# A change to a kernel

A Trainium2 kernel in Tile for eight cores. Each change is traced through the code before it is run; then its result is given, and at the end why.

## The inputs

The reference program's inputs, by name, type and shape, before any split over the cores:

~~~text
L0_attn_x: bfloat16 [4, 1024, 128]
L0_attn_ln_g: bfloat16 [128]
L0_attn_ln_b: bfloat16 [128]
L0_attn_Wq: bfloat16 [128, 128]
L0_attn_bq: bfloat16 [128]
L0_attn_Wk: bfloat16 [128, 128]
L0_attn_bk: bfloat16 [128]
L0_attn_Wv: bfloat16 [128, 128]
L0_attn_bv: bfloat16 [128]
L0_ffn_g_shared: bfloat16 [128]
L0_ffn_W1_s: bfloat16 [2, 128, 512]
L0_ffn_b1_s: bfloat16 [2, 512]
L0_ffn_W2_s: bfloat16 [2, 512, 128]
L0_ffn_b2_s: bfloat16 [2, 128]
L0_ffn_g_routed: bfloat16 [128]
L0_ffn_W1_r: bfloat16 [8, 128, 512]
L0_ffn_b1_r: bfloat16 [8, 512]
L0_ffn_W2_r: bfloat16 [8, 512, 128]
L0_ffn_b2_r: bfloat16 [8, 128]
L0_ffn_centroids: bfloat16 [128, 8]
~~~

## The kernel

This version passes the check below.

~~~python
import concourse.bass as bass
from concourse import mybir
from concourse.masks import make_identity
F32 = mybir.dt.float32
FR = mybir.dt.float32r
BF16 = mybir.dt.bfloat16
I32 = mybir.dt.int32
U32 = mybir.dt.uint32
ALU = mybir.AluOpType
AF = mybir.ActivationFunctionType
AX = mybir.AxisListType
G = 4
SCALE = 1.0 / (8.0 ** 0.5)
L_LO, L_HI = 2.0 ** -60, 2.0 ** 100
EPS = 1e-5
RMS_EPS = 1.1920928955078125e-07
E_CONST = 2.718281828459045
def input_shard_spec():
    return {"L0_attn_x": (("core_a", "core_b"), None, None)}
def flat(ap):
    return ap.rearrange("p a b -> p (a b)")
def kernel(tc, ins, outs):
    nc = tc.nc
    with (
        tc.sbuf_pool(name="const", bufs=1) as cp,
        tc.sbuf_pool(name="work", bufs=1) as wp,
        tc.psum_pool(name="ps", bufs=1) as pp,
    ):
        with tc.manual_schedule():
            _body(tc, nc, ins, outs[0], cp, wp, pp)
def _body(tc, nc, ins, out, cp, wp, pp):
    x = ins["L0_attn_x"][0]
    pid = nc.partition_id()
    half = pid & 1
    DV, PO, AC, PE = nc.vector, nc.gpsimd, nc.scalar, nc.tensor
    x_sb = cp.tile([128, 8, 128], BF16, name="x_sb")
    xo_sb = cp.tile([128, 4, 128], BF16, name="xo_sb")
    wq_raw = cp.tile([128, 128], BF16, name="wq_raw")
    wk_raw = cp.tile([128, 128], BF16, name="wk_raw")
    wv = cp.tile([128, 128], BF16, name="wv")
    brow_raw = cp.tile([1, 2, 128], BF16, name="brow_raw")
    colb = cp.tile([128, 4], BF16, name="colb")
    g0b = cp.tile([128, 2], BF16, name="g0b")
    bv_bc = cp.tile([128, 128], BF16, name="bv_bc")
    w1 = cp.tile([128, 10, 512], BF16, name="w1")
    w1z = cp.tile([128, 10, 512], BF16, name="w1z")
    w1p = cp.tile([128, 10, 512], BF16, name="w1p")
    w2 = cp.tile([128, 10, 4, 128], BF16, name="w2")
    b2 = cp.tile([10, 128], BF16, name="b2")
    cent_b = cp.tile([128, 8], BF16, name="cent_b")
    xr = x.rearrange("(t p) d -> p t d", p=128)
    nc.sync.dma_start(out=x_sb[:, 0:4, :], in_=xr[:, 0:4, :])
    nc.scalar.dma_start(out=x_sb[:, 4:8, :], in_=xr[:, 4:8, :])
    AC.preload_act_table_set("natural_log_exp_and_others")
    sy = nc.sync.dma_start
    sy(out=wk_raw[:], in_=ins["L0_attn_Wk"][:, :])
    sy(out=wq_raw[:], in_=ins["L0_attn_Wq"][:, :])
    sy(out=colb[:, 0:1], in_=ins["L0_attn_ln_g"][:, None])
    sy(out=colb[:, 1:2], in_=ins["L0_attn_ln_b"][:, None])
    sy(out=brow_raw[:, 0, :], in_=ins["L0_attn_bq"][None, :])
    sy(out=brow_raw[:, 1, :], in_=ins["L0_attn_bk"][None, :])
    sy(out=wv[:], in_=ins["L0_attn_Wv"][:, :])
    sy(out=bv_bc[:], in_=ins["L0_attn_bv"][None, :].broadcast_to([128, 128]))
    sy(out=colb[:, 2:3], in_=ins["L0_ffn_g_shared"][:, None])
    sy(out=colb[:, 3:4], in_=ins["L0_ffn_g_routed"][:, None])
    sy(out=g0b[:, 0:1], in_=ins["L0_ffn_g_shared"][None, 0:1].broadcast_to([128, 1]))
    sy(out=g0b[:, 1:2], in_=ins["L0_ffn_g_routed"][None, 0:1].broadcast_to([128, 1]))
    for nm, lo, hi in (("s", 0, 2), ("r", 2, 10)):
        a = ins["L0_ffn_W1_" + nm]
        sy(out=w1[:, lo:hi, :], in_=a.rearrange("e c h -> c e h"))
        sy(out=w1z[:, lo:hi, :], in_=a.rearrange("e c h -> c e h")[0:1, :, :].broadcast_to([128, hi - lo, 512]))
    sy(
        out=xo_sb[:],
        in_=x[bass.ds(half * 512, 512), :].rearrange("(t p) d -> p t d", p=128),
    )
    sy(out=w2[:, 0:2, :, :], in_=ins["L0_ffn_W2_s"].rearrange("e (a p) c -> p e a c", p=128))
    sy(out=w2[:, 2:10, :, :], in_=ins["L0_ffn_W2_r"].rearrange("e (a p) c -> p e a c", p=128))
    sy(out=b2[0:8, :], in_=ins["L0_ffn_b2_r"][:, :])
    sy(out=b2[8:10, :], in_=ins["L0_ffn_b2_s"][:, :])
    sy(out=cent_b[:], in_=ins["L0_ffn_centroids"][:, :])
    idb = cp.tile([128, 128], BF16, name="idb")
    idf = cp.tile([128, 128], F32, name="idf")
    idr = cp.tile([128, 128], FR, name="idr")
    wqp = cp.tile([128, 16, 32], FR, name="wqp")
    wkp = cp.tile([128, 16, 32], FR, name="wkp")
    wvr = cp.tile([128, 128], FR, name="wvr")
    brow = cp.tile([1, 2, 16, 32], BF16, name="brow")
    ones = cp.tile([1, 2], BF16, name="ones")
    col = cp.tile([128, 4], F32, name="col")
    g0f = cp.tile([128, 2], F32, name="g0f")
    qkb = cp.tile([128, 2, 4], F32, name="qkb")
    vaug = cp.tile([128, 8, 16, 32], BF16, name="vaug")
    lall = cp.tile([128, 2, 4, 2, 4], F32, name="lall")
    iota8 = cp.tile([128, 2, 8], F32, name="iota8")
    iota8i = cp.tile([128, 2, 8], I32, name="iota8i")
    expc = cp.tile([128, 16], F32, name="expc")
    mhalf = cp.tile([128, 2], F32, name="mhalf")
    ones2 = cp.tile([128, 2], F32, name="ones2")
    qp = cp.tile([128, G, 512], FR, name="qp")
    kp = cp.tile([128, G, 1024], FR, name="kp")
    xnT = cp.tile([128, 1024], FR, name="xnT")
    y_tok = cp.tile([128, 4, 128], F32, name="y_tok")
    flag = cp.tile([1, 1], I32, name="flag")
    DV.memset(ones[:], 1.0)
    DV.memset(brow[:], 0.0)
    DV.memset(brow[:, 1, :, 8:9], 1.0)
    make_identity(nc, idb[:])
    PO.memset(wkp[:].bitcast(F32), 0.0)
    PO.memset(wqp[:].bitcast(F32), 0.0)
    make_identity(nc, idf[:])
    PO.memset(vaug[:, :, :, 9:32], 0.0)
    PO.memset(vaug[:, :, :, 8:9], 1.0)
    PO.memset(expc[:], E_CONST)
    PO.memset(ones2[:], 1.0)
    PO.memset(mhalf[:], -0.5)
    PO.iota(iota8i[:], pattern=[[0, 2], [1, 8]], base=0, channel_multiplier=0)
    PO.tensor_copy(iota8[:], iota8i[:])
    z = wp.tile([128, 8, 128], FR, name="z")
    st1 = wp.tile([128, 8, 6], F32, name="st1")
    mv1 = wp.tile([128, 8, 2], F32, name="mv1")
    r1 = wp.tile([128, 8], F32, name="r1")
    nmr = wp.tile([128, 8], F32, name="nmr")
    for hh in range(2):
        sl = slice(4 * hh, 4 * hh + 4)
        for t in range(4 * hh, 4 * hh + 4):
            DV.bn_stats(st1[:, t, :], x_sb[:, t, :])
        for t in range(4 * hh, 4 * hh + 4):
            DV.bn_aggr(mv1[:, t, :], st1[:, t, :])
        DV.tensor_scalar(r1[:, sl], mv1[:, sl, 1], 1.0 + EPS, EPS * EPS, ALU.mult, ALU.add)
        AC.activation(r1[:, sl], r1[:, sl], AF.Ln)
        AC.activation(r1[:, sl], r1[:, sl], AF.Exp, scale=-0.5)
        if hh == 0:
            DV.tensor_copy(idr[:], idb[:])
            DV.tensor_copy(wkp[:, :, 0:8], wk_raw[:].rearrange("p (h d) -> p h d", d=8))
            DV.scalar_tensor_tensor(nmr[:, 0:4], mv1[:, 0:4, 0], -1.0, r1[:, 0:4], ALU.mult, ALU.mult)
    for t in range(4):
        AC.activation(z[:, t, :], x_sb[:, t, :], AF.Identity, scale=r1[:, t : t + 1], bias=nmr[:, t : t + 1])
    DV.tensor_copy(wqp[:, :, 0:8], wq_raw[:].rearrange("p (h d) -> p h d", d=8))
    for t in range(4, 8):
        DV.tensor_scalar(z[:, t, :], x_sb[:, t, :], mv1[:, t, 0:1], r1[:, t : t + 1], ALU.subtract, ALU.mult)
    DV.tensor_copy(col[:, 0:2], colb[:, 0:2])
    for i in (1, 0):
        DV.tensor_copy(brow[:, i, :, 0:8], brow_raw[:, i, :].rearrange("p (h d) -> p h d", d=8))
    def stile():
        return pp.tile([128, 3, 512], F32, name="s", tag="s", bufs=2)
    def mtile(dt=F32):
        return pp.tile([128, 512 * 4 // mybir.dt.size(dt)], dt, name="m", tag="m", bufs=1)
    def ytile():
        return pp.tile([128, 512], F32, name="y", tag="y", bufs=1)
    tx = stile()
    for t in range(8):
        PE.matmul(tx[:, t // 4, (t % 4) * 128 : (t % 4) * 128 + 128], lhsT=z[:, t, :], rhs=idr[:], start=True, stop=True)
    AC.activation(xnT[:, 0:512], tx[:, 0, :], AF.Identity, scale=col[:, 0:1], bias=col[:, 1:2])
    DV.tensor_scalar(xnT[:, 512:1024], tx[:, 1, :], col[:, 0:1], col[:, 1:2], ALU.mult, ALU.add)
    bq = mtile()
    for i in range(2):
        for g in range(G):
            c = 2 * (4 * i + g)
            PE.matmul(bq[:, c : c + 2], lhsT=flat(brow[:, i, 4 * g : 4 * g + 4, :]), rhs=ones[:], start=True, stop=True)
    DV.tensor_copy(
        qkb[:].rearrange("p i g -> p (i g)"), bq[:, 0:16].rearrange("p (k two) -> p k two", two=2)[:, :, 0]
    )
    def project(ps, g, i, lo, n, eng):
        wpad = (wqp, wkp)[i]
        dst = (qp, kp)[i][:, g, lo : lo + n]
        rhs = xnT[:, bass.ds(half * 512 + lo, n)] if i == 0 else xnT[:, lo : lo + n]
        PE.matmul(ps, lhsT=flat(wpad[:, 4 * g : 4 * g + 4, :]), rhs=rhs, start=True, stop=True)
        b = qkb[:, i, g : g + 1]
        if eng is AC:
            AC.activation(dst, ps, AF.Identity, bias=b)
        else:
            DV.tensor_scalar(dst, ps, b, None, ALU.add)
    def values(k):
        vp = mtile()
        for u in range(4):
            t = 4 * k + u
            PE.matmul(vp[:, u * 128 : u * 128 + 128], lhsT=xnT[:, t * 128 : t * 128 + 128], rhs=wvr[:], start=True, stop=True)
        for u in range(0, 4, 2):
            t = 4 * k + u
            DV.tensor_tensor(
                vaug[:, t : t + 2, :, 0:8],
                vp[:, u * 128 : u * 128 + 256].rearrange("p (u h d) -> p u h d", u=2, d=8),
                bv_bc[:].rearrange("p (h d) -> p h d", d=8).unsqueeze(1).broadcast_to([128, 2, 16, 8]),
                ALU.add,
            )
    items = [(hf, g, k, j) for hf in range(2) for g in range(G) for k in range(4) for j in range(4)]
    steps = []
    for hf in range(2):
        own = items[64 * hf : 64 * hf + 64]
        steps += [own[i : i + 3] for i in range(0, 64, 3)]
    NA = len(steps) // 2
    NS = len(steps)
    ptile = {}
    yt = {}
    def scores(i):
        s = stile()
        n = len(steps[i])
        for u in range(2):
            for c, (hf, g, k, j) in enumerate(steps[i]):
                kt = 2 * k + u
                PE.matmul(
                    s[:, c, u * 256 : u * 256 + 256],
                    lhsT=kp[32 * j : 32 * j + 32, g, kt * 128 : kt * 128 + 128],
                    rhs=qp[32 * j : 32 * j + 32, g, hf * 256 : hf * 256 + 256],
                    start=True,
                    stop=True,
                    tile_position=(32 * j, 0),
                )
        p = wp.tile([128, 3, 512], BF16, name="p", tag="p", bufs=5)
        AC.activation(p[:, :n, :], s[:, :n, :], AF.Exp, scale=SCALE)
        for c, it in enumerate(steps[i]):
            ptile[it] = (i, p, c)
    def av(batch):
        for u in range(2):
            for it in batch:
                hf, g, k, j = it
                _, p, c = ptile[it]
                kt = 2 * k + u
                if kt == 0 and j == 0:
                    yt[hf, g] = ytile()
                PE.matmul(
                    yt[hf, g][32 * j : 32 * j + 32, 0:256],
                    lhsT=vaug[:, kt, 4 * g + j, :],
                    rhs=p[:, c, u * 256 : u * 256 + 256],
                    start=(kt == 0),
                    stop=(kt == 7),
                    tile_position=(0, 32 * j),
                )
    def finish_a(hf, g):
        yT = wp.tile([128, 256], F32, name="yT", tag="yT", bufs=2)
        DV.tensor_copy(yT[:], yt[hf, g][:, 0:256])
        yt[hf, g] = yT
    def finish_b(hf, g):
        yT = yt[hf, g]
        tp = mtile()
        for t in range(2):
            PE.transpose(tp[:, t * 128 : t * 128 + 128], yT[:, t * 128 : t * 128 + 128], idf[:])
        tv = tp[:, 0:256].rearrange("p (t j r) -> p t j r", t=2, r=32)
        lv = lall[:, hf, g, :, :]
        rc = wp.tile([128, 2, 4], F32, name="rc", tag="rc", bufs=2)
        DV.reciprocal(rc[:], tv[:, :, :, 8])
        dst = y_tok[:, 2 * hf : 2 * hf + 2, 32 * g : 32 * g + 32]
        DV.tensor_tensor(
            dst.rearrange("p t (j d) -> p t j d", d=8),
            tv[:, :, :, 0:8],
            rc[:].unsqueeze(3).broadcast_to([128, 2, 4, 8]),
            ALU.mult,
        )
        DV.tensor_copy(lv, tv[:, :, :, 8])
        DV.tensor_tensor(dst, dst, xo_sb[:, 2 * hf : 2 * hf + 2, 32 * g : 32 * g + 32], ALU.add)
    def verdict():
        lf = lall[:].rearrange("p a b c d -> p (a b c d)")
        m = wp.tile([128, 64], F32, name="gm")
        mn = wp.tile([128, 1], F32, name="gmn")
        DV.tensor_single_scalar(m[:], lf, L_LO, ALU.is_ge)
        DV.scalar_tensor_tensor(m[:], lf, L_HI, m[:], ALU.is_le, ALU.mult)
        DV.tensor_reduce(mn[:], m[:], AX.X, ALU.min)
        tot = mtile()
        PE.matmul(tot[0:1, 0:2], lhsT=mn[:], rhs=ones2[:], start=True, stop=True)
        DV.tensor_single_scalar(flag[:], tot[0:1, 0:1], 127.5, ALU.is_ge)
    g0w = [False]
    def fold(e):
        k = 0 if e < 2 else 1
        if not g0w[0]:
            g0w[0] = True
            DV.tensor_copy(col[:, 2:4], colb[:, 2:4])
            DV.tensor_copy(g0f[:], g0b[:])
        DV.tensor_scalar(w1z[:, e, :], w1z[:, e, :], g0f[:, k : k + 1], None, ALU.mult)
        DV.scalar_tensor_tensor(
            w1p[:, e, :], w1[:, e, :], col[:, 2 + k : 3 + k], w1z[:, e, :], ALU.mult, ALU.subtract
        )
        if e == 9:
            sy(out=w1p[0:1, 0:2, :], in_=ins["L0_ffn_b1_s"][None, :, :])
            sy(out=w1p[0:1, 2:10, :], in_=ins["L0_ffn_b1_r"][None, :, :])
    def row_max():
        mx = wp.tile([128, 4, 16], F32, name="mx")
        for t in range(4):
            for h in range(16):
                g, j = h // 4, h % 4
                s = stile()
                for c in range(2):
                    PE.matmul(
                        s[:, c, :],
                        lhsT=qp[32 * j : 32 * j + 32, g, t * 128 : t * 128 + 128],
                        rhs=kp[32 * j : 32 * j + 32, g, c * 512 : c * 512 + 512],
                        start=True, stop=True, tile_position=(32 * j, 0),
                    )
                DV.tensor_reduce(mx[:, t, h : h + 1], s[:, 0:2, :], AX.XY, ALU.max, negate=True)
        aug = wp.tile([128, 4, 16, 32], F32, name="aug")
        DV.memset(aug[:], 0.0)
        DV.tensor_copy(aug[:, :, :, 8], mx[:])
        for t in range(4):
            for g in range(G):
                a = mtile()
                PE.transpose(a[:, 0:128], flat(aug[:, t, 4 * g : 4 * g + 4, :]), idf[:])
                d = qp[:, g, t * 128 : t * 128 + 128]
                DV.tensor_tensor(d, d, a[:, 0:128], ALU.add)
    mv2 = wp.tile([128, 4, 2], F32, name="mv2")
    rr = wp.tile([128, 2, 2, 2], F32, name="rr")
    rrv = wp.tile([128, 2, 2, 2], F32, name="rrv")
    un = wp.tile([128, 4, 128], F32, name="un")
    uhT = wp.tile([128, 512], BF16, name="uhT")
    ulT = wp.tile([128, 512], BF16, name="ulT")
    u1T = wp.tile([128, 512], BF16, name="u1T")
    gt = wp.tile([128, 4, 8], F32, name="gt")
    gT = wp.tile([10, 512], BF16, name="gT")
    acc = wp.tile([128, 4, 128], F32, name="acc")
    ob = wp.tile([128, 4, 128], BF16, name="ob")
    hA = wp.tile([128, 10, 4, 256], BF16, name="hA")
    def ln2(hf):
        st = wp.tile([128, 2, 6], F32, name="st2", tag="st2", bufs=2)
        for t in range(2):
            DV.bn_stats(st[:, t, :], y_tok[:, 2 * hf + t, :])
        for t in range(2):
            DV.bn_aggr(mv2[:, 2 * hf + t, :], st[:, t, :])
        var = mv2[:, 2 * hf : 2 * hf + 2, 1]
        DV.tensor_scalar(rrv[:, hf, 1, :], var, 1.0 + RMS_EPS, RMS_EPS * EPS, ALU.mult, ALU.add)
        DV.tensor_scalar(rrv[:, hf, 0, :], var, EPS, None, ALU.add)
        PO.tensor_tensor(rr[:, hf, 1, :], rrv[:, hf, 1, :], mhalf[:], ALU.pow)
        for t in range(2):
            tt = 2 * hf + t
            DV.tensor_scalar(
                un[:, tt, :], y_tok[:, tt, :], mv2[:, tt, 0:1], rr[:, hf, 1, t : t + 1], ALU.subtract, ALU.mult
            )
        PO.tensor_tensor(rr[:, hf, 0, :], rrv[:, hf, 0, :], mhalf[:], ALU.pow)
    def u_transpose(hf):
        up = mtile()
        for t in range(2):
            PE.transpose(up[:, t * 128 : t * 128 + 128], un[:, 2 * hf + t, :], idf[:])
        hs = slice(256 * hf, 256 * hf + 256)
        DV.tensor_copy(uhT[:, hs], up[:, 0:256])
        DV.tensor_copy(u1T[:, hs], uhT[:, hs])
        DV.memset(u1T[0:1, hs], 1.0)
        DV.tensor_tensor(ulT[:, hs], up[:, 0:256], uhT[:, hs], ALU.subtract)
    def router(hf):
        lgt = mtile()
        lg = lgt[:, 0:16].rearrange("p (t e) -> p t e", e=8)
        for t in range(2):
            ts = slice((2 * hf + t) * 128, (2 * hf + t) * 128 + 128)
            PE.matmul(lg[:, t, :], lhsT=uhT[:, ts], rhs=cent_b[:], start=True, stop=False)
            PE.matmul(lg[:, t, :], lhsT=ulT[:, ts], rhs=cent_b[:], start=False, stop=True)
        def w(name, shape, dt=F32):
            return wp.tile(shape, dt, name=name, tag=name, bufs=2)
        r2i = w("r2i", [128, 2])
        DV.reciprocal(r2i[:], rr[:, hf, 1, :])
        DV.scalar_tensor_tensor(r2i[:], r2i[:], -1.0, rr[:, hf, 0, :], ALU.mult, ALU.mult)
        sc = w("sc", [128, 2, 8])
        DV.tensor_tensor(sc[:], lg, r2i[:].unsqueeze(2).broadcast_to([128, 2, 8]), ALU.mult)
        PO.tensor_tensor(sc[:], expc[:].rearrange("p (t e) -> p t e", e=8), sc[:], ALU.pow)
        DV.tensor_scalar(sc[:], sc[:], 1.0, None, ALU.add)
        DV.reciprocal(sc[:], sc[:])
        ssum = w("ssum", [128, 2])
        DV.tensor_reduce(ssum[:], sc[:], AX.X, ALU.add)
        DV.reciprocal(ssum[:], ssum[:])
        m8 = w("m8", [128, 2, 8])
        i8 = w("i8", [128, 2, 8], U32)
        for t in range(2):
            DV.max(m8[:, t, :], sc[:, t, :])
        for t in range(2):
            DV.max_index(i8[:, t, :], m8[:, t, :], sc[:, t, :])
        i2 = w("i2", [128, 2, 2])
        DV.tensor_copy(i2[:], i8[:, :, 0:2])
        ma = w("ma", [128, 2, 8])
        mb = w("mb", [128, 2, 8])
        DV.tensor_tensor(ma[:], iota8[:], i2[:, :, 0:1].broadcast_to([128, 2, 8]), ALU.is_equal)
        DV.tensor_tensor(mb[:], iota8[:], i2[:, :, 1:2].broadcast_to([128, 2, 8]), ALU.is_equal)
        DV.tensor_tensor(ma[:], ma[:], mb[:], ALU.add)
        gth = gt[:, 2 * hf : 2 * hf + 2, :]
        DV.tensor_tensor(sc[:], sc[:], ssum[:].unsqueeze(2).broadcast_to([128, 2, 8]), ALU.mult)
        DV.tensor_tensor(gth, sc[:], ma[:], ALU.mult)
        gb = w("gb", [128, 2, 10], BF16)
        DV.memset(gb[:], 1.0)
        DV.tensor_copy(gb[:, :, 0:8], gth)
        gp = mtile(BF16)
        for t in range(2):
            PE.transpose(gp[0:10, t * 128 : t * 128 + 128], gb[:, t, :], idb[:])
        DV.tensor_copy(gT[:, 256 * hf : 256 * hf + 256], gp[0:10, 0:256])
    def residual(hf):
        for t in range(2 * hf, 2 * hf + 2):
            DV.tensor_scalar(
                acc[:, t, :], y_tok[:, t, :], mv2[:, t, 0:1], rr[:, hf, 0, t - 2 * hf : t - 2 * hf + 1],
                ALU.subtract, ALU.mult,
            )
        tt = slice(2 * hf, 2 * hf + 2)
        DV.tensor_tensor(acc[:, tt, :], acc[:, tt, :], y_tok[:, tt, :], ALU.add)
    def up_a(e, a):
        hp = mtile()
        for u in range(2):
            PE.matmul(
                hp[:, u * 256 : u * 256 + 256], lhsT=w1p[:, e, (a + u) * 128 : (a + u) * 128 + 128], rhs=u1T[:, 0:256],
                start=True, stop=True,
            )
        DV.tensor_copy(hA[:, e, a : a + 2, :], hp[:].rearrange("p (u t) -> p u t", u=2))
    oflip = [0]
    def otile():
        oflip[0] ^= 1
        return mtile() if oflip[0] else ytile()
    def shared_mm(ov, h, t):
        for e in (0, 1):
            for a in range(4):
                PE.matmul(ov, lhsT=h(e, a), rhs=w2[:, e, a, :], start=(e == 0 and a == 0), stop=False)
        PE.matmul(ov, lhsT=gT[:, t * 128 : t * 128 + 128], rhs=b2[:], start=False, stop=True)
    def routed_mm(ov, h, e):
        for a in range(4):
            PE.matmul(ov, lhsT=h(e, a), rhs=w2[:, e, a, :], start=(a == 0), stop=(a == 3))
    def combine(ov, e, t):
        dst = ob if e == 9 else acc
        DV.scalar_tensor_tensor(dst[:, t, :], ov, gt[:, t, e - 2 : e - 1], acc[:, t, :], ALU.mult, ALU.add)
    pj = stile()
    project(pj[:, 0, :], 0, 1, 0, 512, DV)
    project(pj[:, 2, :], 0, 0, 0, 512, AC)
    project(pj[:, 1, :], 0, 1, 512, 512, DV)
    DV.tensor_copy(wvr[:], wv[:])
    EG = 7
    hTA = [cp.tile([128, 4, 256], BF16, name=f"hTA{e}") for e in range(10)]
    def front(first):
        tasks = {}
        def at(i, f):
            tasks.setdefault(i, []).append(f)
        if first:
            at(0, lambda: values(0))
            at(1, lambda: values(1))
            for n, (g, i, lo) in enumerate([(g, i, lo) for g in range(1, G) for i, lo in ((0, 0), (1, 0), (1, 512))]):
                at(2 + n + (n // 3), lambda g=g, i=i, lo=lo: project(mtile()[:], g, i, lo, 512, DV))
            for e in range(10):
                at(4 + e * 3 // 2, lambda e=e: fold(e))
        b0 = NA + 3
        at(b0, lambda: ln2(0))
        at(b0 + 1, lambda: u_transpose(0))
        ups = [(e, a) for e in range(EG) for a in (0, 2)]
        for n, (e, a) in enumerate(ups):
            at(b0 + 2 + n, lambda e=e, a=a: up_a(e, a))
        at(b0 + 3, lambda: router(0))
        at(b0 + 6, lambda: residual(0))
        queue = []
        fin = []
        def avs(i, most):
            done = 0
            batch = []
            while queue and ptile[queue[0]][0] <= i - 2 and done < most:
                it = queue.pop(0)
                batch.append(it)
                done += 1
                if it[2] == 3 and it[3] == 3:
                    av(batch)
                    finish_a(it[0], it[1])
                    fin.append(it[0:2])
                    return
            av(batch)
        for i in range(NS):
            scores(i)
            queue.extend(steps[i])
            pend = fin[:]
            fin.clear()
            avs(i, 5)
            for f in pend:
                finish_b(*f)
            for f in tasks.pop(i, ()):
                f()
        for i in sorted(tasks):
            for f in tasks[i]:
                f()
        while queue or fin:
            pend = fin[:]
            fin.clear()
            avs(NS + 8, 16)
            for f in pend:
                finish_b(*f)
        for e in range(4):
            AC.activation(hTA[e][:], hA[:, e, :, :], AF.Gelu)
        ln2(1)
        verdict()
        u_transpose(1)
    front(True)
    ok = nc.values_load(flag[0:1, 0:1], min_val=0, max_val=1)
    with tc.If(ok == 0, preferred_fallthrough_block=False):
        row_max()
        front(False)
    ev = [cp.tile([128, 8, n * 128], BF16, name=f"ev{k}") for k, n in enumerate((2, 1, 1))]
    with tc.collective(replica_groups=[list(range(8))], shared_outs=[v[:] for v in ev], sems=3) as cc:
        def send(k, tiles):
            src = ob[:, tiles[0] : tiles[-1] + 1, :].rearrange("p t c -> p (t c)")
            cc.remote_dma_broadcast_einops(ev[k][:], src, remote_sem=cc.sems[k], repeat="R p f -> S p R f")
        def down_a(e):
            o = otile()
            for t in range(2):
                ov = o[:, t * 128 : t * 128 + 128]
                def h(ee, a, t=t):
                    return hTA[ee][:, a, t * 128 : t * 128 + 128]
                if e == 1:
                    shared_mm(ov, h, t)
                else:
                    routed_mm(ov, h, e)
            if e == 1:
                DV.tensor_tensor(
                    acc[:, 0:2, :], acc[:, 0:2, :], o[:, 0:256].rearrange("p (t c) -> p t c", c=128), ALU.add
                )
            else:
                for t in range(2):
                    combine(o[:, t * 128 : t * 128 + 128], e, t)
        hpA = {}
        def up_direct(e):
            hpA[e] = stile()
            for a in range(4):
                PE.matmul(
                    hpA[e][:, a // 2, (a % 2) * 256 : (a % 2) * 256 + 256],
                    lhsT=w1p[:, e, a * 128 : a * 128 + 128], rhs=u1T[:, 0:256], start=True, stop=True,
                )
        groups = [(0, 1, 2), (3, 4, 5), (6, 7, 8), (9,)]
        jobs = [(t, es) for t in (2, 3) for es in groups]
        hpB, hB = {}, {}
        def up_b(n):
            t, es = jobs[n]
            hpB[n] = stile()
            for c, e in enumerate(es):
                for a in range(4):
                    PE.matmul(
                        hpB[n][:, c, a * 128 : a * 128 + 128],
                        lhsT=w1p[:, e, a * 128 : a * 128 + 128],
                        rhs=u1T[:, t * 128 : t * 128 + 128],
                        start=True, stop=True,
                    )
        def gelu_b(n):
            t, es = jobs[n]
            hs = wp.tile([128, 3, 512], BF16, name="hTB", tag="hTB", bufs=4)
            AC.activation(hs[:, 0 : len(es), :], hpB[n][:, 0 : len(es), :], AF.Gelu)
            for c, e in enumerate(es):
                hB[t, e] = hs[:, c, :]
        def down_b(n):
            t, es = jobs[n]
            o = otile()
            def h(e, a):
                return hB[t, e][:, a * 128 : a * 128 + 128]
            for c, e in enumerate(es):
                ov = o[:, c * 128 : c * 128 + 128]
                if e == 1:
                    shared_mm(ov, h, t)
                elif e > 1:
                    routed_mm(ov, h, e)
            for c, e in enumerate(es):
                ov = o[:, c * 128 : c * 128 + 128]
                if e == 1:
                    DV.tensor_tensor(acc[:, t, :], acc[:, t, :], ov, ALU.add)
                elif e > 1:
                    combine(ov, e, t)
        up_direct(7)
        up_direct(8)
        for e in range(4, EG):
            AC.activation(hTA[e][:], hA[:, e, :, :], AF.Gelu)
        for e in range(EG, 10):
            if e == 9:
                up_direct(9)
            AC.activation(hTA[e][:].rearrange("p a t -> p (a t)"), hpA[e][:, 0:2, :].rearrange("p b c -> p (b c)"), AF.Gelu)
            if e == 8:
                up_b(0)
            if e == 7:
                for k in (1, 2, 3):
                    down_a(k)
                router(1)
                residual(1)
                down_a(4)
                down_a(5)
                down_a(6)
            down_a(e)
        up_b(1)
        send(0, (0, 1))
        for n in range(len(jobs)):
            gelu_b(n)
            if n + 2 < len(jobs):
                up_b(n + 2)
            down_b(n)
            if n == 3:
                send(1, (2,))
        send(2, (3,))
        for k in range(3):
            cc.wait_inc(cc.sems[k], 16, acquire=[ev[k][:]])
    ov = out[:, :, :].flatten().rearrange("(r t p d) -> p r t d", t=4, p=128, d=128)
    for k, n, t in ((0, 0, 0), (0, 1, 1), (1, 0, 2), (2, 0, 3)):
        eng = (nc.sync, nc.scalar)[t % 2]
        eng.dma_start(out=ov[:, :, t, :], in_=ev[k][:, :, n * 128 : n * 128 + 128])
~~~

## The check

Each version is built for the chip and then run in the instruction-level simulator with its race detector on. The run must end, and the outputs must be finite and agree with the reference within bounds. A version can fail by a data race, a semaphore race, a deadlock, NaN or inf, wrong values, a read of memory that it has not written, or a refusal by the build. The simulator fills memory that was never written with NaN and refuses most reads of bytes that still belong to an earlier tile. Tile gives a tile its slot at its first write; tiles of one tag take their slots in the order in which the code first writes them, while other ready work may be reordered; a deadlock over slots is found when the kernel is built.

## Change 1, to the kernel above

~~~diff
--- before.py
+++ after.py
@@ -10,6 +10,8 @@
 AF = mybir.ActivationFunctionType
 AX = mybir.AxisListType
 G = 4
+WARM = 10
+FILL = 256
 SCALE = 1.0 / (8.0 ** 0.5)
 L_LO, L_HI = 2.0 ** -60, 2.0 ** 100
 EPS = 1e-5
@@ -101,6 +103,8 @@
     xnT = cp.tile([128, 1024], FR, name="xnT")
     y_tok = cp.tile([128, 4, 128], F32, name="y_tok")
     flag = cp.tile([1, 1], I32, name="flag")
+    warm = cp.tile([128, 512], BF16, name="warm")
+    DV.memset(warm[:], 0.0)
     DV.memset(ones[:], 1.0)
     DV.memset(brow[:], 0.0)
     DV.memset(brow[:, 1, :, 8:9], 1.0)
@@ -133,8 +137,10 @@
             DV.tensor_copy(idr[:], idb[:])
             DV.tensor_copy(wkp[:, :, 0:8], wk_raw[:].rearrange("p (h d) -> p h d", d=8))
             DV.scalar_tensor_tensor(nmr[:, 0:4], mv1[:, 0:4, 0], -1.0, r1[:, 0:4], ALU.mult, ALU.mult)
-    for t in range(4):
-        AC.activation(z[:, t, :], x_sb[:, t, :], AF.Identity, scale=r1[:, t : t + 1], bias=nmr[:, t : t + 1])
+            for t in range(4):
+                AC.activation(
+                    z[:, t, :], x_sb[:, t, :], AF.Identity, scale=r1[:, t : t + 1], bias=nmr[:, t : t + 1]
+                )
     DV.tensor_copy(wqp[:, :, 0:8], wq_raw[:].rearrange("p (h d) -> p h d", d=8))
     for t in range(4, 8):
         DV.tensor_scalar(z[:, t, :], x_sb[:, t, :], mv1[:, t, 0:1], r1[:, t : t + 1], ALU.subtract, ALU.mult)
@@ -147,16 +153,19 @@
         return pp.tile([128, 512 * 4 // mybir.dt.size(dt)], dt, name="m", tag="m", bufs=1)
     def ytile():
         return pp.tile([128, 512], F32, name="y", tag="y", bufs=1)
+    wps = stile()
+    for _ in range(WARM):
+        PE.matmul(wps[:, 0, :], lhsT=warm[:, 0:128], rhs=warm[:], start=True, stop=True)
     tx = stile()
     for t in range(8):
         PE.matmul(tx[:, t // 4, (t % 4) * 128 : (t % 4) * 128 + 128], lhsT=z[:, t, :], rhs=idr[:], start=True, stop=True)
-    AC.activation(xnT[:, 0:512], tx[:, 0, :], AF.Identity, scale=col[:, 0:1], bias=col[:, 1:2])
-    DV.tensor_scalar(xnT[:, 512:1024], tx[:, 1, :], col[:, 0:1], col[:, 1:2], ALU.mult, ALU.add)
     bq = mtile()
     for i in range(2):
         for g in range(G):
             c = 2 * (4 * i + g)
             PE.matmul(bq[:, c : c + 2], lhsT=flat(brow[:, i, 4 * g : 4 * g + 4, :]), rhs=ones[:], start=True, stop=True)
+    AC.activation(xnT[:, 0:512], tx[:, 0, :], AF.Identity, scale=col[:, 0:1], bias=col[:, 1:2])
+    DV.tensor_scalar(xnT[:, 512:1024], tx[:, 1, :], col[:, 0:1], col[:, 1:2], ALU.mult, ALU.add)
     DV.tensor_copy(
         qkb[:].rearrange("p i g -> p (i g)"), bq[:, 0:16].rearrange("p (k two) -> p k two", two=2)[:, :, 0]
     )
@@ -195,6 +204,8 @@
     def scores(i):
         s = stile()
         n = len(steps[i])
+        if FILL:
+            PE.matmul(s[:, 0, 0:FILL], lhsT=warm[:, 0:128], rhs=warm[:, 0:FILL], start=True, stop=True)
         for u in range(2):
             for c, (hf, g, k, j) in enumerate(steps[i]):
                 kt = 2 * k + u
@@ -248,13 +259,17 @@
         )
         DV.tensor_copy(lv, tv[:, :, :, 8])
         DV.tensor_tensor(dst, dst, xo_sb[:, 2 * hf : 2 * hf + 2, 32 * g : 32 * g + 32], ALU.add)
-    def verdict():
+    vd = {}
+    def verdict_a():
         lf = lall[:].rearrange("p a b c d -> p (a b c d)")
         m = wp.tile([128, 64], F32, name="gm")
         mn = wp.tile([128, 1], F32, name="gmn")
         DV.tensor_single_scalar(m[:], lf, L_LO, ALU.is_ge)
         DV.scalar_tensor_tensor(m[:], lf, L_HI, m[:], ALU.is_le, ALU.mult)
         DV.tensor_reduce(mn[:], m[:], AX.X, ALU.min)
+        vd[0] = mn
+    def verdict_b():
+        mn = vd[0]
         tot = mtile()
         PE.matmul(tot[0:1, 0:2], lhsT=mn[:], rhs=ones2[:], start=True, stop=True)
         DV.tensor_single_scalar(flag[:], tot[0:1, 0:1], 127.5, ALU.is_ge)
@@ -317,12 +332,13 @@
         DV.tensor_scalar(rrv[:, hf, 1, :], var, 1.0 + RMS_EPS, RMS_EPS * EPS, ALU.mult, ALU.add)
         DV.tensor_scalar(rrv[:, hf, 0, :], var, EPS, None, ALU.add)
         PO.tensor_tensor(rr[:, hf, 1, :], rrv[:, hf, 1, :], mhalf[:], ALU.pow)
+        PO.tensor_tensor(rr[:, hf, 0, :], rrv[:, hf, 0, :], mhalf[:], ALU.pow)
+    def ln2_b(hf):
         for t in range(2):
             tt = 2 * hf + t
             DV.tensor_scalar(
                 un[:, tt, :], y_tok[:, tt, :], mv2[:, tt, 0:1], rr[:, hf, 1, t : t + 1], ALU.subtract, ALU.mult
             )
-        PO.tensor_tensor(rr[:, hf, 0, :], rrv[:, hf, 0, :], mhalf[:], ALU.pow)
     def u_transpose(hf):
         up = mtile()
         for t in range(2):
@@ -332,7 +348,9 @@
         DV.tensor_copy(u1T[:, hs], uhT[:, hs])
         DV.memset(u1T[0:1, hs], 1.0)
         DV.tensor_tensor(ulT[:, hs], up[:, 0:256], uhT[:, hs], ALU.subtract)
-    def router(hf):
+    rt = {}
+    rtile = {}
+    def router1(hf):
         lgt = mtile()
         lg = lgt[:, 0:16].rearrange("p (t e) -> p t e", e=8)
         for t in range(2):
@@ -340,13 +358,18 @@
             PE.matmul(lg[:, t, :], lhsT=uhT[:, ts], rhs=cent_b[:], start=True, stop=False)
             PE.matmul(lg[:, t, :], lhsT=ulT[:, ts], rhs=cent_b[:], start=False, stop=True)
         def w(name, shape, dt=F32):
-            return wp.tile(shape, dt, name=name, tag=name, bufs=2)
+            if (name, hf) not in rtile:
+                rtile[name, hf] = cp.tile(shape, dt, name=f"{name}{hf}")
+            return rtile[name, hf]
         r2i = w("r2i", [128, 2])
         DV.reciprocal(r2i[:], rr[:, hf, 1, :])
         DV.scalar_tensor_tensor(r2i[:], r2i[:], -1.0, rr[:, hf, 0, :], ALU.mult, ALU.mult)
         sc = w("sc", [128, 2, 8])
         DV.tensor_tensor(sc[:], lg, r2i[:].unsqueeze(2).broadcast_to([128, 2, 8]), ALU.mult)
         PO.tensor_tensor(sc[:], expc[:].rearrange("p (t e) -> p t e", e=8), sc[:], ALU.pow)
+        rt[hf] = (w, sc)
+    def router2(hf):
+        w, sc = rt[hf]
         DV.tensor_scalar(sc[:], sc[:], 1.0, None, ALU.add)
         DV.reciprocal(sc[:], sc[:])
         ssum = w("ssum", [128, 2])
@@ -371,18 +394,21 @@
         gb = w("gb", [128, 2, 10], BF16)
         DV.memset(gb[:], 1.0)
         DV.tensor_copy(gb[:, :, 0:8], gth)
+        rt[hf] = gb
+    def router3(hf):
+        gb = rt[hf]
         gp = mtile(BF16)
         for t in range(2):
             PE.transpose(gp[0:10, t * 128 : t * 128 + 128], gb[:, t, :], idb[:])
         DV.tensor_copy(gT[:, 256 * hf : 256 * hf + 256], gp[0:10, 0:256])
     def residual(hf):
         for t in range(2 * hf, 2 * hf + 2):
-            DV.tensor_scalar(
+            PO.tensor_scalar(
                 acc[:, t, :], y_tok[:, t, :], mv2[:, t, 0:1], rr[:, hf, 0, t - 2 * hf : t - 2 * hf + 1],
                 ALU.subtract, ALU.mult,
             )
         tt = slice(2 * hf, 2 * hf + 2)
-        DV.tensor_tensor(acc[:, tt, :], acc[:, tt, :], y_tok[:, tt, :], ALU.add)
+        PO.tensor_tensor(acc[:, tt, :], acc[:, tt, :], y_tok[:, tt, :], ALU.add)
     def up_a(e, a):
         hp = mtile()
         for u in range(2):
@@ -407,9 +433,9 @@
         dst = ob if e == 9 else acc
         DV.scalar_tensor_tensor(dst[:, t, :], ov, gt[:, t, e - 2 : e - 1], acc[:, t, :], ALU.mult, ALU.add)
     pj = stile()
-    project(pj[:, 0, :], 0, 1, 0, 512, DV)
-    project(pj[:, 2, :], 0, 0, 0, 512, AC)
-    project(pj[:, 1, :], 0, 1, 512, 512, DV)
+    project(pj[:, 0, 0:256], 0, 1, 0, 256, DV)
+    project(pj[:, 1, 0:256], 0, 0, 0, 256, AC)
+    project(pj[:, 2, 0:256], 0, 1, 256, 256, DV)
     DV.tensor_copy(wvr[:], wv[:])
     EG = 7
     hTA = [cp.tile([128, 4, 256], BF16, name=f"hTA{e}") for e in range(10)]
@@ -419,19 +445,23 @@
             tasks.setdefault(i, []).append(f)
         if first:
             at(0, lambda: values(0))
+            at(0, lambda: project(mtile()[:], 0, 1, 512, 512, DV))
             at(1, lambda: values(1))
+            at(3, lambda: project(mtile()[:, 0:256], 0, 0, 256, 256, DV))
             for n, (g, i, lo) in enumerate([(g, i, lo) for g in range(1, G) for i, lo in ((0, 0), (1, 0), (1, 512))]):
                 at(2 + n + (n // 3), lambda g=g, i=i, lo=lo: project(mtile()[:], g, i, lo, 512, DV))
             for e in range(10):
                 at(4 + e * 3 // 2, lambda e=e: fold(e))
         b0 = NA + 3
-        at(b0, lambda: ln2(0))
+        at(b0, lambda: (ln2(0), ln2_b(0)))
         at(b0 + 1, lambda: u_transpose(0))
         ups = [(e, a) for e in range(EG) for a in (0, 2)]
         for n, (e, a) in enumerate(ups):
             at(b0 + 2 + n, lambda e=e, a=a: up_a(e, a))
-        at(b0 + 3, lambda: router(0))
-        at(b0 + 6, lambda: residual(0))
+        at(b0 + 3, lambda: router1(0))
+        at(b0 + 4, lambda: residual(0))
+        at(b0 + 7, lambda: router2(0))
+        at(b0 + 10, lambda: router3(0))
         queue = []
         fin = []
         def avs(i, most):
@@ -466,11 +496,32 @@
             avs(NS + 8, 16)
             for f in pend:
                 finish_b(*f)
-        for e in range(4):
+        for e in range(5):
             AC.activation(hTA[e][:], hA[:, e, :, :], AF.Gelu)
         ln2(1)
-        verdict()
+        verdict_a()
+        down_a(1)
+        ln2_b(1)
         u_transpose(1)
+        verdict_b()
+        down_a(2)
+        router1(1)
+        down_a(3)
+    def down_a(e):
+        o = otile()
+        for t in range(2):
+            ov = o[:, t * 128 : t * 128 + 128]
+            def h(ee, a, t=t):
+                return hTA[ee][:, a, t * 128 : t * 128 + 128]
+            if e == 1:
+                shared_mm(ov, h, t)
+            else:
+                routed_mm(ov, h, e)
+        if e == 1:
+            DV.tensor_tensor(acc[:, 0:2, :], acc[:, 0:2, :], o[:, 0:256].rearrange("p (t c) -> p t c", c=128), ALU.add)
+        else:
+            for t in range(2):
+                combine(o[:, t * 128 : t * 128 + 128], e, t)
     front(True)
     ok = nc.values_load(flag[0:1, 0:1], min_val=0, max_val=1)
     with tc.If(ok == 0, preferred_fallthrough_block=False):
@@ -481,23 +532,6 @@
         def send(k, tiles):
             src = ob[:, tiles[0] : tiles[-1] + 1, :].rearrange("p t c -> p (t c)")
             cc.remote_dma_broadcast_einops(ev[k][:], src, remote_sem=cc.sems[k], repeat="R p f -> S p R f")
-        def down_a(e):
-            o = otile()
-            for t in range(2):
-                ov = o[:, t * 128 : t * 128 + 128]
-                def h(ee, a, t=t):
-                    return hTA[ee][:, a, t * 128 : t * 128 + 128]
-                if e == 1:
-                    shared_mm(ov, h, t)
-                else:
-                    routed_mm(ov, h, e)
-            if e == 1:
-                DV.tensor_tensor(
-                    acc[:, 0:2, :], acc[:, 0:2, :], o[:, 0:256].rearrange("p (t c) -> p t c", c=128), ALU.add
-                )
-            else:
-                for t in range(2):
-                    combine(o[:, t * 128 : t * 128 + 128], e, t)
         hpA = {}
         def up_direct(e):
             hpA[e] = stile()
@@ -545,22 +579,23 @@
                     combine(ov, e, t)
         up_direct(7)
         up_direct(8)
-        for e in range(4, EG):
+        for e in range(5, EG):
             AC.activation(hTA[e][:], hA[:, e, :, :], AF.Gelu)
+        down_a(4)
+        router2(1)
+        down_a(5)
+        residual(1)
         for e in range(EG, 10):
             if e == 9:
                 up_direct(9)
-            AC.activation(hTA[e][:].rearrange("p a t -> p (a t)"), hpA[e][:, 0:2, :].rearrange("p b c -> p (b c)"), AF.Gelu)
+            AC.activation(
+                hTA[e][:].rearrange("p a t -> p (a t)"), hpA[e][:, 0:2, :].rearrange("p b c -> p (b c)"), AF.Gelu
+            )
+            if e == 7:
+                down_a(6)
+                router3(1)
             if e == 8:
                 up_b(0)
-            if e == 7:
-                for k in (1, 2, 3):
-                    down_a(k)
-                router(1)
-                residual(1)
-                down_a(4)
-                down_a(5)
-                down_a(6)
             down_a(e)
         up_b(1)
         send(0, (0, 1))
~~~

### Trace

1. The hunks in order.
   - `WARM`, `FILL`: constants.
   - `warm`: a bf16 [128,512] tile in `cp`, zeroed on DVE.
   - The first four `z` activations move inside `hh == 0`.
   - `wps = stile()` takes ten full-array matmuls.
   - The `bq` matmuls move ahead of the `xnT` evacuation.
   - `scores` gains a fill matmul into `s[:, 0, 0:FILL]`.
   - `verdict` is split in two, `ln2` in two, and `router` in three, with router tiles cached in `cp`.
   - `residual` moves from DVE to GpSimd.
   - The group-0 projections are cut to 256 columns, with the rest as tasks at steps 0 and 3.
   - Task positions of the router parts and `residual(0)` shift.
   - The `front` tail runs five GELUs and `down_a(1..3)`; `down_a` moves out of the collective.
   - The collective opening is reordered.

2. Moved `z`. The activation reads `r1[:, t]` and `nmr[:, t]` for t = 0..3. In trip hh=0, `r1[:, 0:4]` gets Ln then Exp, and `nmr[:, 0:4]` is written by `scalar_tensor_tensor` just before the moved loop. Trip hh=1 touches only `r1[:, 4:8]`. The producers are ahead of the readers.

3. `wps` and tag s. There are two slots of three banks. First writes come in this order: `wps` (slot 0), `tx` (slot 1), `pj` (slot 0), `scores(0)` (slot 1). Does a tile that nobody reads block its slot? Its accessors are only the ten PE matmuls, so it is released after them. `tx` is released by the two `xnT` reads, which the code issues before `pj` is written. PSUM stays 2*3 + 1 + 1 = 8 banks. There is no cycle here.

4. `bq` before `xnT`. The `bq` matmuls read `brow` and `ones`, both written earlier on DVE. Tag m's first tile is `bq`, and its reader is the `qkb` copy, issued before `values(0)` takes the next m tile. The ACT and DVE reads of `col[:, 0:2]` still follow its copy.

5. Fill matmul. It writes bank 0 of `s`, columns 0..255, across all 128 rows of the array, with `start=True`. The next write is `s[:, 0, 0:256]` from row tile 32j, also with `start=True`. Could zeros survive or be added? `first_mm` clears the bits of the bank and overwrites; u=1 again uses `start=True` in the other half, and nothing accumulates. The u=0, c=0 write covers exactly the filled 256 columns, even in the last step, which has one item (64 = 21*3 + 1).

6. Same fill: could two TensorE writes meet in one bank? The Trainium skill warns of different row tiles writing one bank at once, and says a tile whose row group is free may overlap. The fill occupies all four row groups, tile j's among them, so the two are not disjoint row tiles; the TensorE page also has matmuls starting and completing in program order. Whether the checker treats a full-array and a 32-row matmul as different row tiles is not printed, so a small doubt remains.

7. Group-0 projections. `kp[:, 0]` gets columns 0..255 and 256..511 before `front`, and `qp[:, 0]` gets 0..255.
   - Step 0 has (k0; j0,1,2): kt 0,1, columns 0..255.
   - Step 1 adds k1: kt 2,3, columns 256..511.
   - Step 2 reaches k2: kt 4,5, columns 512..767. The task at 0 runs after `scores(0)`, so columns 512..1023 are written in code before `scores(2)`.
   - `qp` columns 256..511 are read from hf=1, step 22; they are written at step 3.
   - Group 1 begins at item 16, in step 5; its projections sit at 2, 3 and 4.
   
   The ps widths match: `mtile()[:, 0:256]` against n=256. `wvr` is copied before `front`.

8. Tag m, one slot. In step 0, `values(0)` fills and DVE reads, then `project` takes a fresh tile and DVE reads. Each user writes on PE and reads on DVE before the next user is issued. In the tail the sequence is `down_a(1)` (m), `u_transpose(1)` (m), `verdict_b` (m), `down_a(2)` (y), `router1(1)` (m), `down_a(3)` (m), and every one is consumed inside its own function. On the second pass `oflip` starts at 1, so m and y swap; the y tiles of attention were already copied out by `finish_a`.

9. Split router. NA = 22, so b0 = 25: `ln2(0)` at 25, `u_transpose` 26, `router1` 28, `residual` 29, `router2` 32, `router3` 35, `up_a` 27..40. `sc` is written by GpSimd pow in `router1` and read in `router2` through `rt[0] = (w, sc)`. `gb` passes the same way. Is `rt[1]` intact after the If? `front(False)` calls `router1(1)` again with the cached tiles, so either path leaves the same `sc1` written, and `router2(1)` in the collective reads it. Each `rtile` entry belongs to one hf, so no slot is recycled while live.

10. `down_a` before the If. Its closure is defined before `front(True)` is called. `down_a(1)` needs `hTA[0]`, `hTA[1]`, `gT[:, 0:256]` (step 35), `b2`, and `acc[:, 0:2]` from `residual(0)`. `down_a(2)` and `down_a(3)` need `gt` columns 0 and 1, written by `router2(0)`. Does running them twice count the experts twice? `front(False)` calls `residual(0)` at step 29, whose `tensor_scalar` overwrites `acc[:, 0:2]` before the adds. The sum restarts. `acc[:, 2:4]` is first written by `residual(1)`, after the If.

11. Hoisted GELU: `hTA[4]` reads `hA[:, 4]`, filled by `up_a(4, …)` before the loop ends; the later loop starts at 5, so each of 0..6 is produced once per pass.

12. GpSimd `residual`. Operands are `y_tok`, `mv2`, `rr` and `acc`, all SBUF fp32, so the no-PSUM rule holds. Each core works on its own 16 partitions, so the add after the two `tensor_scalar` calls crosses no core boundary. Ordering against DVE `acc` accesses comes from Tile's tracking.

13. Split `ln2`: both pows precede `ln2_b`; `un` reads `rr[:, hf, 1]` after its pow. For `verdict`, `mn` is kept in `vd[0]`, and `flag` is still written before `values_load`.

14. Collective opening. `up_direct(7)` and `(8)` hold both s slots; gelu 7 frees one for `up_b(0)`, gelu 8 frees the other for `up_direct(9)`, whose gelu follows. `router2(1)`, `residual(1)` and `router3(1)` all precede `down_b(0)`, which needs `gt`, `acc` and `gT` for t=2. `down_a(4..9)` run once each; `ob[:, 0:2]` is complete before `send(0)`.

15. Space. `warm` adds 1 KiB; the router tiles replace two-buffer tags with two named tiles, so growth is about 1 KiB on roughly 190 KiB, against about 208 KiB.

16. Nothing followed leads to a failure. The riskiest new access is the full-array fill into bank 0 just ahead of a row-tiled score matmul; it is closed by shared rows, in-order matmuls and the `start=True` write over the same 256 columns. The next is `down_a` running twice, closed by the overwrite in `residual(0)`. The forecast is that the version passes.

Verdict before the run: it passes the check (chance of passing: 86 in 100).

### Result

The version passed the check.

## Why change 1 passed

A near version read memory that it had not written, or went out of bounds:

~~~text
concourse.bass_interp.WorkerFailure: Worker process crashed during simulation: 1 (exit code 1), 2 (exit code 1), 3 (exit code 1), 4 (exit code 1), 5 (exit code 1), 6 (exit code 1), 7 (exit code 1), 8 (exit code 1)
Worker 1 raised RuntimeError: Attempt to read data for sbuf tensor sc_2631 (id: 223) accessed memory that's potentially conflicting with
- sc_1333 (line 360, id: 146)
(The other workers' errors are in this exception's `raised`, and on stderr.)
~~~

From that version to this one:

~~~diff
--- before.py
+++ after.py
@@ -350,4 +350,5 @@
         DV.tensor_tensor(ulT[:, hs], up[:, 0:256], uhT[:, hs], ALU.subtract)
     rt = {}
+    rtile = {}
     def router1(hf):
         lgt = mtile()
@@ -358,5 +359,7 @@
             PE.matmul(lg[:, t, :], lhsT=ulT[:, ts], rhs=cent_b[:], start=False, stop=True)
         def w(name, shape, dt=F32):
-            return wp.tile(shape, dt, name=name, tag=name, bufs=2)
+            if (name, hf) not in rtile:
+                rtile[name, hf] = cp.tile(shape, dt, name=f"{name}{hf}")
+            return rtile[name, hf]
         r2i = w("r2i", [128, 2])
         DV.reciprocal(r2i[:], rr[:, hf, 1, :])
~~~

The easiest break is `sc` crossing the conditional. `router1(1)` writes it at the end of `front(True)` and again inside `tc.If(ok == 0, …)` through `front(False)`. `router2(1)` reads it after the join through `rt[hf] = (w, sc)`. Python traces both bodies, so `rt[1]` holds whatever tile the last traced call returned.

In the near version `w` ran `wp.tile(shape, dt, name=name, tag=name, bufs=2)` on every call. Four calls rotated through two slots, and `rt[1]` named a tile written only inside the If. When that arm is not taken, its bytes still belong to an earlier `sc`. The message says this: the read of `sc_2631` conflicts with `sc_1333`. It gives line 360 for `sc_1333`, which by the diff below is the `return wp.tile(…)` line of `w`; it does not say which call made either tile. The code does: with the arm skipped, only `router2(1)` reads an `sc` that was never written, so `sc_2631` is the tile made in the arm and `sc_1333` one from the first pass.

`if (name, hf) not in rtile` makes one `cp` tile per name and half. Both passes write that tile, so the read after the join finds it written on either path.

The rule that decides is the check's refusal of bytes still held by an earlier tile, together with the tracing order in the code. The same two-buffer `w` stands in the kernel before the change, protected because the whole `router(1)` ran after the join, writer and readers together.

The trace in hindsight. The forecast was right. Step 9 decided it: it asked whether `rt[1]` survives the If and closed it with the cached tiles, "either path leaves the same `sc1` written". The near run supports that.

Step 11 is false in "each of 0..6 is produced once per pass". `range(5)` in `front` covers `hTA[0]` to `hTA[4]` per pass; `hTA[5]` and `hTA[6]` come from `range(5, EG)`, once in all, after the If.

Step 16 ranked the fill matmul as riskiest; the near run failed at the router tiles. The pass settles step 6's doubt for this checker only; on a chip it is not run.

To carry over. When a helper is split so that one part writes a tile inside code traced both before and within an If, and another part reads it after the join, check that the Python name refers to one tile written on both paths. A rotating tag that hands out a new tile per call leaves the name on the arm's tile.
